# A change to a kernel

A Trainium2 kernel in raw Bass. Each change is traced through the code before it is run; then its result is given, and at the end why.

## The inputs

From the reference program:

~~~python
kernel_name = 'mk_vit_tower_d1_tok_img1024_r4_b172aa'
~~~

The reference program's inputs, by name, type and shape:

~~~text
x: float32 [8, 256, 256, 1]
L0_tok_Wa: float32 [1024, 1]
L0_tok_ba: float32 [1]
L0_tok_Wd1: float32 [3072, 3]
L0_tok_bd1: float32 [3]
L0_tok_Wd2: float32 [12288, 3]
L0_tok_bd2: float32 [3]
L0_tok_Wd3: float32 [49152, 3]
L0_tok_bd3: float32 [3]
L0_attn_A: float32 [64]
L0_attn_Wb: float32 [256, 64]
L0_attn_bb: float32 [64]
L0_attn_Wc: float32 [64, 256]
L0_attn_bc: float32 [256]
L0_attn_Wd: float32 [256, 256]
L0_attn_bd: float32 [256]
L0_attn_Wdelta: float32 [256, 64]
L0_attn_bdelta: float32 [64]
L0_ffn_clip_x: float32 [1]
L0_ffn_clip_down: float32 [1]
L0_ffn_w_gate: float32 [704, 256]
L0_ffn_w_up: float32 [704, 256]
L0_ffn_w_down: float32 [256, 704]
~~~

## The kernel

This version passes the check below. Parts that the changes do not touch are left out, as marked.

~~~python
from contextlib import ExitStack
import concourse.bass as bass
from concourse import mybir
def build_tower(nc, x, dot_weights, mixer_weights, channel_params, row_params, gate_rows, up_rows, down_rows, out):
    fp32, bf16, i16 = mybir.dt.float32, mybir.dt.bfloat16, mybir.dt.int16
    ALU, ACT, AX = mybir.AluOpType, mybir.ActivationFunctionType, mybir.AxisListType
    P = 128
    IMAGES, T, C, _ = x.shape
    HALVES = 2
    B = IMAGES // HALVES
    S = P // B
    R = T // S
    CH = C // P
    HID = P // 2
    INTER = down_rows.shape[2] - HID
    NT = INTER // P
    REST = INTER - NT * P
    TILES = NT + 1
    BLK = 512
    NBLK = HALVES * P * R // BLK
    TPB = BLK // P
    PAIR = B // 2 * T
    QMAX = 127.0
    EPS = 1e-5
    NW = 10
    A_, V_, H_, D_ = range(4)
    REF_ORDER = (H_, V_, D_)
    with ExitStack() as ctx:
# ... lines 29 to 32 left out
        class Arena:
            def __init__(self, name, floats):
                self.tensor, self.floats, self.at = sb(name, [P, floats]), floats, 0
            def take(self, shape, dt=fp32, size=4):
                n = 1
                for k in shape[1:]:
                    n *= k
                words = n * size // 4
                v = self.tensor[0:shape[0], self.at:self.at + words]
                self.at += words
                assert self.at <= self.floats
                if dt != fp32:
                    v = v.bitcast(dt)
                names = "abcde"[:len(shape) - 1]
                sizes = dict(zip(names, shape[1:]))
                return v.rearrange(f"p ({' '.join(names)}) -> p {' '.join(names)}", **sizes) if len(names) > 1 else v
            def clear(self):
                self.at = 0
        early = Arena("early", R * C // 4 + R * C // 16 + 2 * HALVES * R * C + 2 * (R * C + R * C // 4 + R * C // 16))
        raw = Arena("raw", 3 * TILES * C * 3 // 2)
# ... lines 53 to 65 left out
        xt = early.take([P, HALVES, R, C])
# ... lines 67 to 70 left out
        mixer_w = sb("mixer_w", [P, 2 * CH * HID + CH * C + C])
        wdel_t = mixer_w[:, 0:CH * HID].rearrange("p (a n) -> p a n", a=CH)
        wb_t = mixer_w[:, CH * HID:2 * CH * HID].rearrange("p (a n) -> p a n", a=CH)
        wd_t = mixer_w[:, 2 * CH * HID:2 * CH * HID + CH * C].rearrange("p (a n) -> p a n", a=CH)
        wc_t = mixer_w[:, 2 * CH * HID + CH * C:]
# ... lines 76 to 78 left out
        wg_f = raw.take([P, TILES, C])
        wu_f = raw.take([P, TILES, C])
        wdn_f = raw.take([P, CH, TILES * P])
        bandT = early.take([P, HALVES, 16, P])
        lohi = [early.take([P, 2, R >> n, C >> (n + 1)]) for n in range(3)]
        band = [middle.take([P, HALVES, 4, (R * C) >> (2 * n + 2)]) for n in range(3)]
# ... lines 85 to 94 left out
        vband = [middle.take([P, HALVES, (R * C) >> (2 * n + 2)]) for n in range(3)]
        syn = [early.take([P, 2, R >> n, C >> (n + 1)]) for n in range(3)]
        avg3 = sb("avg3", [P, HALVES, C >> 3])
        rec = [sb("h0", [P, HALVES, R, C])] + [early.take([P, R >> n, C >> n]) for n in (1, 2)]
# ... lines 99 to 104 left out
        xnT = bandT.rearrange("p h n q -> p h (n q)").rearrange("p h (c t) -> p h c t", c=CH)
        acol = sb("acol", [P, 5])
        za = state_mem.take([P, HALVES, PAIR])
        sp = state_mem.take([P, HALVES, PAIR])
        relu = state_mem.take([P, HALVES, PAIR])
        delta = state_mem.take([P, PAIR])
        csum = state_mem.take([P, PAIR])
        alog = state_mem.take([P, HALVES, PAIR])
        eup = state_mem.take([P, HALVES, PAIR])
        edn = state_mem.take([P, HALVES, PAIR])
        bbar = state_mem.take([P, HALVES, PAIR])
        bsh = state_mem.take([P, PAIR])
        hs = state_mem.take([P, PAIR])
        hT = state_mem.take([P, HALVES, PAIR])
        wabs = sb("wabs", [P, 3, TILES])
        wscale = sb("wscale", [P, 3, TILES])
# ... lines 121 to 127 stand in the diff
        wqT = sb("wqT", [P, 36, P], bf16)
        diag = sb("diag", [P, CH, P])
        dn_row = sb("dn_row", [P, C])
        out_row = sb("out_row", [P, C])
# ... lines 132 to 137 left out
        gscale = sb("gscale", [P, 2, TILES])
        state_mem.clear()
        xq_i = state_mem.take([P, HALVES, R, C], i16, 2)
        xq = state_mem.take([P, HALVES, R, C], bf16, 2)
        xqT = state_mem.take([P, NBLK, CH, BLK], bf16, 2)
        NU = NBLK * NT + NBLK // 2
        SIL, UPS = 5, 2
# ... lines 145 to 150 stand in the diff
        ascale = sb("ascale", [P, 1])
        ainv = sb("ainv", [P, 1])
        raw.clear()
        act_i = raw.take([P, NU, BLK], i16, 2)
# ... lines 155 to 161 stand in the diff
        early.clear()
        res = early.take([P, NPAIR, 2 * C])
        bank = [ctx.enter_context(nc.psum_tensor(f"bank{n}", [P, 512], fp32)) for n in range(8)]
        OWN = [4, 0]
        def own(half, k):
            return bank[OWN[half] + k]
        def xq_bank(c):
            return bank[6 + c][:, :].bitcast(bf16)[:, 0:BLK]
        def xqT_of(k, c):
            if k == 0:
                return xqT[:, 0, c, :]
            return xqT[:, k, :, :].rearrange("p c t -> p (c t)").rearrange("p (i c q) -> p c i q", i=TPB, c=CH)[:, c]
# ... lines 174 to 188 left out
        stats_ready, rstd_ready, nmr_ready = sem("stats_ready"), sem("rstd_ready"), sem("nmr_ready")
        xn_ready, xn_late_ready, xnT_psum, xnT_ready = sem("xn_ready"), sem("xn_late_ready"), sem("xnT_psum"), sem("xnT_ready")
        proj_done, relu_ready, sp_ready = sem("proj_done"), sem("relu_ready"), sem("sp_ready")
        delta_ready, bbar_ready = sem("delta_ready"), sem("bbar_ready")
        alog_ready, edn_ready, eup_ready, hT_ready = sem("alog_ready"), sem("edn_ready"), sem("eup_ready"), sem("hT_ready")
# ... lines 194 to 197 left out
        winv_ready, wi_ready, wq_ready = sem("winv_ready"), sem("wi_ready"), sem("wq_ready")
        wqT_ready = sem("wqT_ready")
        wqT_in = [sem(f"wqT_in{kind}") for kind in range(3)]
# ... lines 201 to 214 left out
        class Steps:
            def __init__(self, engine, semaphore):
                self.engine, self.semaphore, self.n = engine, semaphore, 0
            def mark(self, instruction):
                self.n += 1
                instruction.then_inc(self.semaphore, 1)
                return self.n
            def wait(self, n):
                self.engine.wait_ge(self.semaphore, n)
            def link(self, instruction):
                self.wait(self.mark(instruction))
# ... lines 226 to 231 left out
        for u, (t, k0, k1) in enumerate(units):
# ... lines 233 to 235 left out
        UNITS_BY_BLOCK = [sum(1 for _, k0, k1 in units if max(k0, k1 or 0) <= k) for k in range(NBLK)]
        QUANT_ORDER, BLOCK_DONE = [], {}
        for k in range(NBLK):
            if k % 2 == 0:
                QUANT_ORDER.append(unit_of[NT, k])
# ... lines 241 to 252 stand in the diff
        def dve_units(n):
            return n - pool_units(n)
        block = ctx.enter_context(nc.Block())
        @block.sync
        def _(sp_eng):
            xv = x.rearrange("(h b) (s r) c o -> h (b s) r (c o)", h=HALVES, s=S)
            for n, rows in enumerate(FIRST_LOADS):
                if n % 2 == 0:
                    sp_eng.dma_start(xt[:, 0, rows, :], xv[0][:, rows, :]).then_inc(x_in[n], 16)
            sp_eng.dma_start(wT[:, :], dot_weights).then_inc(wT_in, 16)
            sp_eng.dma_start(xt[:, 1, :, :], xv[1]).then_inc(x_in[-1], 16)
            sp_eng.dma_start(bias10[:, :], row_params[0:1, 2 * C:2 * C + NW]).then_inc(rows_sem, 16)
            sp_eng.dma_start(bias_rows[:, :], row_params[0, 0:2 * C].partition_broadcast(P)).then_inc(bias_in, 16)
            sp_eng.dma_start(cols[:, :], channel_params).then_inc(col_in, 16)
            sp_eng.dma_start(wg_f[:, :, :], gate_rows).then_inc(gate_in, 16)
# ... lines 268 to 283 stand in the diff
                for cut in ((slice(0, 2 * C),) if n < NPAIR - 1 else (slice(0, C), slice(C, 2 * C))):
                    if n in POOL_PAIRS:
                        sp_eng.wait_ge(res_ready, POOL_PAIRS.index(n) + 1)
                    else:
# ... lines 288 to 292 left out
        def _(pool):
            seq = Steps(pool, pool_seq)
            seq.mark(nc.gpsimd.memset(ident[:, :], 0.0))
            seq.link(nc.gpsimd.memset(ones[:, :], 1.0))
            nc.gpsimd.affine_select(out=ident[:, :], in_=ident[:, :], compare_op=ALU.not_equal, fill=1.0, base=0,
                                    pattern=[[-1, P]], channel_multiplier=1).then_inc(ident_ready, 1)
            seq.link(nc.gpsimd.affine_select(out=same_image[:, :], in_=ones[:, :], compare_op=ALU.is_ge, fill=0.0,
# ... lines 300 to 303 left out
            seq.link(nc.gpsimd.memset(own_strip[:, :], 0.0))
            for b in range(B):
                step = nc.gpsimd.affine_select(out=own_strip[:, :], in_=own_strip[:, :], compare_op=ALU.not_equal, fill=1.0,
                                               base=-S * b, pattern=[[-1, S]], channel_multiplier=1)
                if b == B - 1:
                    step.then_inc(own_ready, 1)
                else:
# ... lines 311 to 316 stand in the diff
                seq.link(nc.gpsimd.memset(edn[:, half, 0:PAIR:T], 1.0))
            nc.gpsimd.memset(eps[:, :], EPS).then_inc(consts, 1)
            def add_bias(half):
                pool.wait_ge(hT_ready, half + 1)
                for n in range(R // 2):
                    rows = h[:, half, 2 * n:2 * n + 2, :]
# ... lines 323 to 335 stand in the diff
                pool.wait_ge(up_out, m + 1)
                nc.gpsimd.tensor_tensor(act[:, u, :], up_s[:, m % UPS, :], silu[:, u % SIL, :],
                                        ALU.mult).then_inc(pool_act_ready, 1)
# ... lines 339 to 345 left out
        def _(pe):
            def transpose(dst, src, eye):
                return nc.tensor.transpose(dst, src, eye)
            def keep_warm(count, into):
                for _ in range(count):
                    nc.tensor.matmul(into[:, :], ident16[:, :], restart[:, 0:PAIR // 2].bitcast(bf16), start=True, stop=True)
            def spread(dst, column):
                return transpose(dst, column.to_broadcast([P, P]), ident[:, :])
            def haar_level(n):
                rows, width = R >> n, C >> (n + 1)
# ... lines 356 to 361 left out
                src = band[n - 1][:, 1, A_, :].rearrange("p (r c) -> p r c", r=rows)
                dst = own(0, n + 1)[:, 0:2 * rows * width].rearrange("p (b r c) -> p b r c", b=4, c=width)
# ... lines 364 to 367 left out
                for m, ((row, column), eye, to) in enumerate(terms):
                    pixels = src[:, row::2, column::2]
                    count = len(range(4)[to])
                    last = nc.tensor.matmul(dst[:, to, :, :], eye[:, :],
                                            pixels.unsqueeze(1).to_broadcast([P, count, rows // 2, width]),
                                            start=(m == 0), stop=(m == len(terms) - 1), skip_group_check=True)
                last.then_inc(haar_psum, 1)
            def bands_transposed(half, m):
# ... lines 376 to 381 left out
                for n in range(4 * g, 4 * g + 4):
# ... lines 383 to 388 left out
                    last = transpose(own(half, m)[:, (n % 4) * P:(n % 4 + 1) * P], piece, ident[:, :])
                last.then_inc(bT_psum[half], 1)
            def finest_dots(half, m):
# ... lines 392 to 395 left out
                for r in range(4):
                    nc.tensor.matmul(own(half, 0)[:, 0:3 * S], bandT[:, half, 4 * b + r, :],
                                     wT1[:, b, :, r::4], start=(m + r == 0), stop=(m == 2 and r == 3),
                                     skip_group_check=True)
            def coarse_dots(half):
                lg = own(half, 0)
# ... lines 402 to 407 left out
            def logits(half):
# ... lines 409 to 412 left out
                lz = own(half, 0)[:, NW * S:NW * S + NW]
                nc.tensor.matmul(lz, same_image[:, :], part[:, half, :], start=True, stop=False)
                nc.tensor.matmul(lz, ones[0:1, :], bias10[:, :], start=False, stop=True).then_inc(logits_done, 1)
            def down_scales_spread():
                pe.wait_ge(diag_ready, 1)
                pe.wait_ge(mix_added, R // 2)
                for c in range(CH):
                    last = nc.tensor.matmul(own(0, 1)[:, c * P:(c + 1) * P], ones[:, :], diag[:, c, :],
                                            start=True, stop=True)
                last.then_inc(dn_psum, 1)
            def xn_transposed(half, g):
                for c in range(CH):
# ... lines 425 to 433 stand in the diff
            def projections(half):
                if half == 0:
                    pe.wait_ge(mixer_in, 16)
                pe.wait_ge(xnT_ready, 4 * half + 4)
                for k, w in enumerate((wdel_t, wb_t)):
                    for pair in range(2):
                        for c in range(CH):
                            last = nc.tensor.matmul(own(half, k)[pair * HID:(pair + 1) * HID, :], w[:, c, :],
                                                    xnT[:, half, c, :].rearrange("p (r q) -> p r q", r=R)[:, :, pair * HID:(pair + 1) * HID],
                                                    start=(c == 0), stop=(c == CH - 1))
                    last.then_inc(proj_done, 1)
            MIX = [2, 3, 0, 1]
            def mix_direct(half, banks):
                for n in banks:
                    if n == 2:
                        pe.wait_ge(relu_ready, half + 1)
                    if n == 3:
                        pe.wait_ge(bbar_ready, half + 1)
                    for i in range(2):
                        for c in range(CH):
                            nc.tensor.matmul(own(half, MIX[n])[:, i * C:(i + 1) * C], xnT[:, half, c, (2 * n + i) * P:(2 * n + i + 1) * P],
                                             wd_t[:, c, :], start=(i == 0 and c == 0), stop=False,
                                             skip_group_check=True)
            def mix_state(half, banks):
                pe.wait_ge(hT_ready, half + 1)
                for n in banks:
                    for i in range(2):
                        dst = own(half, MIX[n])[:, i * C:(i + 1) * C]
                        for pair in range(2):
                            p = slice(pair * HID, (pair + 1) * HID)
                            last = nc.tensor.matmul(dst[p, :], hT[p, half, 2 * n + i::R], wc_t[p, :], start=False,
                                                    stop=True, skip_group_check=True)
                    last.then_inc(mix_done, 1)
            def first_block_transposed():
                pe.wait_ge(xq_ready, 1)
                for c in range(CH):
                    for i in range(TPB):
                        last = transpose(xq_bank(c)[:, i * P:(i + 1) * P], xq[:, 0, i, c * P:(c + 1) * P], ident16[:, :])
                    last.then_inc(xqT_psum, 1)
            def gate_up(u):
# ... lines 474 to 480 left out
                for kind, done in ((0, gate_done), (1, up_done)):
                    if u >= 3:
                        if kind == 0:
# ... lines 484 to 488 left out
                    if u == 0:
                        pe.wait_ge(wqT_in[kind], 16)
                    dst = bank[2 * (u % 3) + kind]
                    for n, k in enumerate((k0,) if k1 is None else (k0, k1)):
                        for c in range(CH):
                            w = wqT[:, 12 * kind + 2 * t + c, :]
                            if k1 is None:
                                last = nc.tensor.matmul(dst[:, :], w, xqT_of(k, c), start=(c == 0), stop=(c == CH - 1))
                            else:
                                last = nc.tensor.matmul(dst[n * REST:(n + 1) * REST, :], w[:, 0:REST],
                                                        xqT_of(k, c), start=(c == 0), stop=(c == CH - 1))
                    last.then_inc(done, 1)
            wdT = wqT[:, 24:36, :].rearrange("p (c t) n -> p t c n", c=CH)
            def down_tile(n, i, t, start, stop):
                k = 2 * n // TPB
                q = (2 * n + i) % TPB
                rows = slice(0, P) if t < NT else slice((k % 2) * REST, (k % 2 + 1) * REST)
                return nc.tensor.matmul(down_bank(n, i)[:, i * C:(i + 1) * C].rearrange("p (c n) -> p c n", c=CH),
                                        act_q[rows, unit_of[t, k], q * P:(q + 1) * P], wdT[rows, t, :, :],
                                        start=start, stop=stop, skip_group_check=True)
            def down_block(k):
                for m, t in enumerate((NT, *range(NT))):
                    pe.wait_ge(actq_ready, QUANT_ORDER.index(unit_of[t, k]) + 1)
                    for n in range(k * TPB // 2, (k + 1) * TPB // 2):
                        for i in range(2):
                            last = down_tile(n, i, t, start=(m == 0 and i == 0), stop=(m == NT))
                        if m == NT:
                            last.then_inc(down_done, 1)
            def down(n):
                pe.wait_ge(actq_ready, BLOCK_DONE[2 * n // TPB])
                for i in range(2):
                    if (n, i) == (NPAIR - 1, 1):
                        pe.wait_ge(scaled_ready, 1)
                    for t in range(TILES):
                        last = down_tile(n, i, t, start=(t == 0), stop=(t == NT))
                    if i == 1 or n == NPAIR - 1:
                        last.then_inc(down_done, 1)
            pe.wait_ge(ident_ready, 1)
            pe.wait_ge(x_in[0], 16)
            for _ in range(10):
                nc.tensor.matmul(own(0, 0)[:, 0:P], ident[:, :], ident[:, :], start=True, stop=True)
# ... lines 530 to 541 left out
            finest_dots(1, 0)
            haar_level(2)
            finest_dots(1, 1)
            bands_transposed(1, 3)
# ... lines 546 to 562 stand in the diff
            mix_state(1, range(R // 2))
            down_scales_spread()
            pe.wait_ge(xmax_ready, 1)
            keep_warm(WARM_FFN, own(1, 3))
            pe.wait_ge(xtop_ready, 1)
            spread(own(1, 2)[:, 0:P], xtop[:, 0:1]).then_inc(xtops_psum, 1)
            pe.wait_ge(wqT_ready, 1)
            keep_warm(WARM_SCALE, own(1, 3))
# ... lines 571 to 573 left out
            pe.wait_ge(wqT_in[2], 16)
            keep_warm(WARM_DOWN, bank[7])
            pe.wait_ge(atop_ready, 1)
            spread(bank[6][:, 0:P], atop[:, 0:1]).then_inc(atops_psum, 1)
            keep_warm(WARM_SCALE, bank[7])
# ... lines 579 to 583 left out
        def _(sc):
            seq = Steps(sc, act_seq)
            def coefficients():
                sc.wait_ge(col_in, 16)
                seq.mark(nc.scalar.activation(acol[:, 3:4], cols[:, 0:1], ACT.Relu))
                seq.link(nc.scalar.activation(acol[:, 0:1], cols[:, 0:1], ACT.Abs))
                seq.link(nc.scalar.activation(acol[:, 1:2], acol[:, 0:1], ACT.Exp, scale=-1.0))
                nc.scalar.activation(sig[:, 0, :], cols[:, 3:5], ACT.Exp, scale=-1.0).then_inc(clip_e, 1)
                nc.scalar.activation(acol[:, 2:3], acol[:, 1:2], ACT.Ln, bias=1.0).then_inc(acol_parts, 1)
            def bands_out(half, groups):
                for m in groups:
                    sc.wait_ge(bT_psum[half], m + 1)
                    g = GROUP_ORDER[half][m]
                    nc.scalar.activation(bandT[:, half, 4 * g:4 * g + 4, :].rearrange("p n q -> p (n q)"),
                                         own(half, m)[:, :], ACT.Copy).then_inc(bT_ready[half], 1)
            def haar_level_out(n):
                sc.wait_ge(haar_psum, n)
                size = (R * C) >> (2 * n)
                nc.scalar.activation(band[n][:, 1, :, :].rearrange("p b m -> p (b m)"), own(0, n + 1)[:, 0:size],
# ... lines 603 to 611 left out
            def quantise_weights(kind):
                if kind == 0:
                    sc.wait_ge(winv_ready, 1)
                if kind < 2:
                    for t in range(TILES):
                        last = nc.scalar.activation((wg_i, wu_i)[kind][:, t, :], (wg_f, wu_f)[kind][:, t, :], ACT.Copy,
                                                    scale=winv[:, kind, t:t + 1])
                else:
                    for c in range(CH):
                        last = nc.scalar.activation(wdn_i[:, c, :], wdn_f[:, c, :], ACT.Copy, scale=winv[:, 2, c:c + 1])
                last.then_inc(wi_ready, 1)
            def down_scales_out():
                sc.wait_ge(dn_psum, 1)
                nc.scalar.activation(dn_row[:, :], own(0, 1)[:, 0:C], ACT.Copy).then_inc(wqT_ready, 1)
            def inverse_std(norm, half):
                sc.wait_ge(stats_ready, norm * HALVES + half + 1)
                seq.link(nc.scalar.activation(var[:, norm, half, :], stats[:, norm, half, :, 2], ACT.Ln, bias=eps[:, :],
                                              scale=1.0 / C))
                nc.scalar.activation(rstd[:, norm, half, :], var[:, norm, half, :], ACT.Exp, scale=-0.5).then_inc(rstd_ready, 1)
            def normalise(norm, half, rows):
                sc.wait_ge(nmr_ready, norm * HALVES + half + 1)
                for r in rows:
# ... lines 634 to 641 stand in the diff
                        nc.scalar.activation(xnT[:, half, c, 4 * g * P:4 * (g + 1) * P], own(half, k)[:, :],
                                             ACT.Copy).then_inc(xnT_ready, 1)
            def softplus(half):
                sc.wait_ge(proj_done, 2 * half + 1)
                z = own(half, 0)[:, :].rearrange("p (r q) -> p q r", r=R)
                images = lambda v: v[:, half, :].rearrange("p (q r) -> p q r", r=R)
                step = seq.mark(nc.scalar.activation(images(za), z, ACT.Abs, bias=cols[:, 2:3]))
                nc.scalar.activation(images(relu), z, ACT.Relu, bias=cols[:, 2:3]).then_inc(relu_ready, 1)
                seq.wait(step)
                seq.link(nc.scalar.activation(za[:, half, :], za[:, half, :], ACT.Exp, scale=-1.0))
# ... lines 652 to 658 left out
            for n, rows in enumerate(FIRST_LOADS):
                if n % 2:
                    sc.dma_start(xt[:, 0, rows, :], xv[0][:, rows, :]).then_inc(x_in[n], 16)
            nc.scalar.preload_act_table_set("natural_log_exp_and_others")
            sc.wait_ge(own_ready, 1)
            for level, (lo, hi) in enumerate(((0, 3), (3, 6), (6, NW))):
                nc.scalar.activation(strip_mask[:, lo:hi, :], own_strip[:, :].unsqueeze(1).to_broadcast([P, hi - lo, S]),
                                     ACT.Copy, scale=0.5 ** (level + 1)).then_inc(mask_ready, 1)
# ... lines 667 to 672 stand in the diff
            haar_level_out(1)
# ... lines 674 to 693 stand in the diff
            quantise_weights(1)
            quantise_weights(2)
            inverse_std(1, 0)
            normalise(1, 0, range(R))
            inverse_std(1, 1)
            normalise(1, 1, range(LAST_ACT_ROWS))
# ... lines 700 to 706 left out
            for u, (t, k0, k1) in enumerate(units):
# ... lines 708 to 727 left out
        def _(dve):
            seq = Steps(dve, dve_seq)
            tt, ts, stt = nc.vector.tensor_tensor, nc.vector.tensor_scalar, nc.vector.scalar_tensor_tensor
            def analyse_level(n, half):
                rows, width = R >> n, C >> (n + 1)
                lh = lohi[n]
                dst = band[n][:, half, :, :].rearrange("p b (r c) -> p b r c", c=width)
                def across(src, rr):
                    tt(lh[:, 0, rr, :], src[:, rr, 0::2], src[:, rr, 1::2], ALU.add)
                    return seq.mark(tt(lh[:, 1, rr, :], src[:, rr, 0::2], src[:, rr, 1::2], ALU.subtract))
                def down(first, end):
                    for op, lo in ((ALU.subtract, H_), (ALU.add, A_)):
                        for k in range(2):
                            last = tt(dst[:, lo + k, first // 2:end // 2, :], lh[:, k, first:end:2, :],
                                      lh[:, k, first + 1:end:2, :], op)
                    return last
                if n == 0:
                    for loaded, rr in zip(x_in[:-1], FIRST_LOADS):
                        dve.wait_ge(loaded, 16)
                        step = across(xt[:, half, :, :], rr)
                        if rr.stop in (R // 2, R):
                            seq.wait(step)
                            last = down(rr.stop - R // 2, rr.stop)
                else:
                    src = band[n - 1][:, half, A_, :].rearrange("p (r c) -> p r c", r=rows)
                    seq.wait(across(src, slice(0, rows)))
                    last = down(0, rows)
                last.then_inc(bands[half], 1)
                dve.wait_ge(bands[half], n + 1)
            def across_second():
                dve.wait_ge(x_in[-1], 16)
                tt(lohi[0][:, 0, :, :], xt[:, 1, :, 0::2], xt[:, 1, :, 1::2], ALU.add)
                return seq.mark(tt(lohi[0][:, 1, :, :], xt[:, 1, :, 0::2], xt[:, 1, :, 1::2], ALU.subtract))
            def down_second(op, lo):
                dst = band[0][:, 1, :, :].rearrange("p b (r c) -> p b r c", c=C // 2)
                for k in range(2):
                    last = tt(dst[:, lo + k, :, :], lohi[0][:, k, 0::2, :], lohi[0][:, k, 1::2, :], op)
                return last
            def own_strips(half):
                if half == 0:
                    dve.wait_ge(consts, 1)
                    dve.wait_ge(mask_ready, 3)
                    nc.vector.tensor_copy(ident16[:, :], ident[:, :])
                dve.wait_ge(dots_done, half + 1)
                seq.link(tt(picked[:, half, :, :].rearrange("p j s -> p (j s)"), own(half, 0)[:, 0:NW * S],
                            strip_mask[:, :, :].rearrange("p j s -> p (j s)"), ALU.mult))
                nc.vector.tensor_reduce(part[:, half, :], picked[:, half, :, :], AX.X, ALU.add).then_inc(part_ready, 1)
            def shifted_logits(half):
                dve.wait_ge(logits_done, half + 1)
                lz = own(half, 0)[:, NW * S:NW * S + NW]
                l9 = lz[:, 0:9].rearrange("p (l j) -> p l j", j=3)
                seq.mark(ts(zc[:, half, 9:10], lz[:, 9:10], -1.0, None, ALU.mult))
                seq.link(nc.vector.tensor_reduce(top[:, half, :], l9, AX.X, ALU.max))
# ... lines 781 to 786 stand in the diff
                seq.link(nc.vector.tensor_reduce(den[:, half, 0:3], e9, AX.X, ALU.add))
                seq.link(nc.vector.reciprocal(rden[:, half, :], den[:, half, :]))
                seq.link(tt(rscl[:, half, :], rden[:, half, :], level_scale[:, :], ALU.mult))
                tt(wts[:, half, :].rearrange("p (l j) -> p l j", j=3), e9,
                   rscl[:, half, 0:3].unsqueeze(2).to_broadcast([P, 3, 3]), ALU.mult).then_inc(wts_ready, 1)
                dve.wait_ge(wts_ready, half + 1)
                seq.mark(ts(avg3[:, half, :], band[2][:, half, A_, :], rscl[:, half, 3:4], None, ALU.mult))
                seq.link(ts(wneg[:, half, :], wts[:, half, :], -1.0, None, ALU.mult))
            def synthesise_level(n, half):
# ... lines 796 to 800 left out
                for odd, w in enumerate((wts, wneg)):
                    stt(dst[:, 0, odd::2, :], bandv[:, H_, :, :], w[:, half, 3 * n:3 * n + 1], avg, ALU.mult, ALU.add)
                dve.wait_ge(v_ready, 3 * half + 3 - n)
                for odd, w in enumerate((wts, wneg)):
                    step = seq.mark(stt(dst[:, 1, odd::2, :], bandv[:, D_, :, :], w[:, half, 3 * n + 2:3 * n + 3], vert,
                                        ALU.mult, ALU.add))
                seq.wait(step)
                full = rec[n] if n else h[:, half, :, :]
                tt(full[:, :, 0::2], dst[:, 0, :, :], dst[:, 1, :, :], ALU.add)
                seq.link(tt(full[:, :, 1::2], dst[:, 0, :, :], dst[:, 1, :, :], ALU.subtract))
            def moments(norm, half, n):
                last = nc.vector.bn_stats(stats[:, norm, half, 2 * n:2 * n + 2, :].rearrange("p r k -> p (r k)"),
                                          h[:, half, 2 * n:2 * n + 2, :].rearrange("p r c -> p c r"))
                if n == R // 2 - 1:
                    last.then_inc(stats_ready, 1)
            def centre(norm, half):
                dve.wait_ge(rstd_ready, norm * HALVES + half + 1)
                stt(nmr[:, norm, half, :], stats[:, norm, half, :, 1], -1.0, rstd[:, norm, half, :],
                    ALU.mult, ALU.mult).then_inc(nmr_ready, 1)
            def normalise_rows(norm, half, rows):
                dve.wait_ge(nmr_ready, norm * HALVES + half + 1)
# ... lines 822 to 831 stand in the diff
                seq.link(ts(sig[:, 2, :], sig[:, 2, :], 1.0 / QMAX, None, ALU.mult))
            def weight_maxima(kind):
                if kind < 2:
                    dve.wait_ge((gate_in, up_in)[kind], 16)
                    src = (wg_f, wu_f)[kind][:, :, :]
                    dst = wabs[:, kind, :]
                else:
                    dve.wait_ge(down_in, 16)
                    src, dst = wdn_f[:, :, 0:INTER], wabs[:, 2, 0:CH]
# ... lines 841 to 852 stand in the diff
            def clamp_weights(kind):
                dve.wait_ge(wi_ready, kind + 1)
                src, dst = ((wg_i, wg_q), (wu_i, wu_q), (wdn_i, wdn_q))[kind]
                ts(dst[:, :, :], src[:, :, :], QMAX, -QMAX - 1.0, ALU.min, ALU.max).then_inc(wq_ready, 1)
# ... lines 857 to 860 left out
            def state_input(half):
# ... lines 862 to 864 left out
                stt(images(bbar[:, half, :]), own(half, 1)[:, :].rearrange("p (r q) -> p q r", r=R), cols[:, 1:2],
                    images(delta[:, :]), ALU.add, ALU.mult).then_inc(bbar_ready, 1)
            def log_decay(half):
                dve.wait_ge(delta_ready, half + 1)
                seq.link(nc.vector.tensor_tensor_scan(csum[:, :], restart[:, :], delta[:, :], 0.0,
                                                      ALU.mult, ALU.add))
                if half == 0:
                    dve.wait_ge(acol_ready, 1)
                ts(alog[:, half, :], csum[:, :], acol[:, 4:5], -20.0, ALU.mult, ALU.max).then_inc(alog_ready, 1)
            def state(half):
                dve.wait_ge(edn_ready, half + 1)
                dve.wait_ge(bbar_ready, half + 1)
                seq.link(tt(bsh[:, :], bbar[:, half, :], edn[:, half, :], ALU.mult))
                seq.link(nc.vector.tensor_tensor_scan(hs[:, :], restart[:, :], bsh[:, :], 0.0,
                                                      ALU.mult, ALU.add))
                dve.wait_ge(eup_ready, half + 1)
                tt(hT[:, half, :], eup[:, half, :], hs[:, :], ALU.mult).then_inc(hT_ready, 1)
            def add_mix(half, pairs):
                for n in pairs:
                    dve.wait_ge(mix_done, half * R // 2 + n + 1)
                    dve.wait_ge(biased, half * R // 2 + n + 1)
                    rows = h[:, half, 2 * n:2 * n + 2, :].rearrange("p r c -> p (r c)")
                    tt(rows, own(half, (2, 3, 0, 1)[n])[:, :], rows, ALU.add).then_inc(mix_added, 1)
                    dve.wait_ge(mix_added, half * R // 2 + n + 1)
                    moments(1, half, n)
            def maximum(half, k, rows):
                return nc.vector.tensor_reduce(xmax[:, k:k + 1], xn[:, half, rows, :].rearrange("p r c -> p (r c)"), AX.X,
# ... lines 892 to 894 left out
            seq.wait(across_second())
            down_second(ALU.add, A_).then_inc(bands[1], 1)
            own_strips(0)
            down_second(ALU.subtract, H_).then_inc(bands[1], 1)
            shifted_logits(0)
            band_weights(0)
# ... lines 901 to 912 stand in the diff
            synthesise_level(1, 1)
            synthesise_level(0, 1)
            for n in range(R // 2):
# ... lines 916 to 924 stand in the diff
            weight_scales(weight_maxima(2))
            step_size(1)
            log_decay(1)
            state_input(1)
            add_mix(0, (0,))
            state(1)
            clamp_weights(0)
# ... lines 932 to 950 stand in the diff
            dve.wait_ge(xtops_psum, 1)
            seq.link(nc.vector.tensor_reduce(gmax1[:, :], own(1, 2)[:, 0:P], AX.X, ALU.max))
            seq.link(tt(xscale[:, :], gmax1[:, :], sig[:, 2, 0:1], ALU.mult))
            nc.vector.reciprocal(xinv[:, :], xscale[:, :]).then_inc(xinv_ready, 1)
            dve.wait_ge(xinv_ready, 1)
            def quantise_input(k):
                half, g = divmod(k, R // TPB)
                rows = slice(g * TPB, (g + 1) * TPB)
                if k == 1:
                    dve.wait_ge(xqi_ready, 1)
                else:
                    seq.link(ts(xq_i[:, half, rows, :], xn[:, half, rows, :], xinv[:, 0:1], None, ALU.mult))
                ts(xq[:, half, rows, :], xq_i[:, half, rows, :], QMAX, -QMAX - 1.0, ALU.min, ALU.max).then_inc(xq_ready, 1)
            quantise_input(0)
            ts(gscale[:, :, :], wscale[:, 0:2, :], xscale[:, 0:1], None, ALU.mult).then_inc(gscale_ready, 1)
# ... lines 966 to 976 left out
            for u, (t, k0, k1) in enumerate(units):
                if u not in POOL_UNITS:
                    dve.wait_ge(silu_ready, u + 1)
                    dve.wait_ge(up_done, u + 1)
                    stt(act[:, u, :], bank[2 * (u % 3) + 1][:, :], gscale[:, 1, t:t + 1], silu[:, u % SIL, :],
                        ALU.mult, ALU.mult).then_inc(act_ready, 1)
                if u == 0:
# ... lines 984 to 989 stand in the diff
            dve.wait_ge(atops_psum, 1)
            seq.link(nc.vector.tensor_reduce(amax1[:, :], bank[6][:, 0:P], AX.X, ALU.max))
            seq.link(tt(ascale[:, :], amax1[:, :], sig[:, 2, 1:2], ALU.mult))
            nc.vector.reciprocal(ainv[:, :], ascale[:, :]).then_inc(ainv_ready, 1)
            dve.wait_ge(ainv_ready, 1)
            def clamp(u):
                ts(act_q[:, u, :], act_i[:, u, :], QMAX, -QMAX - 1.0, ALU.min, ALU.max).then_inc(actq_ready, 1)
            def residual(n, first, tiles):
                half, g = divmod(n, R // 2)
                cut = slice(first * C, (first + tiles) * C)
                rows = h[:, half, 2 * g:2 * g + 2, :].rearrange("p r c -> p (r c)")[:, cut]
                step = tt(scaled[:, n % 4, cut].rearrange("p (i c) -> p i c", i=tiles),
                          down_bank(n, first)[:, cut].rearrange("p (i c) -> p i c", i=tiles),
                          out_row[:, :].unsqueeze(1).to_broadcast([P, tiles, C]), ALU.mult)
                if n in POOL_PAIRS:
                    step.then_inc(scaled_ready, 1)
                else:
                    seq.link(step)
                    step = tt(res[:, n, cut], scaled[:, n % 4, cut], rows, ALU.add)
                    step.then_inc(dve_res_ready, 1)
# ... lines 1010 to 1017 left out
            for m, u in enumerate(QUANT_ORDER + [None]):
                if u in ROUND_ON_DVE:
                    rounded[u] = seq.mark(ts(act_i[:, u, :], act[:, u, :], ainv[:, 0:1], None, ALU.mult))
                if m:
                    v = QUANT_ORDER[m - 1]
                    if v in rounded:
                        seq.wait(rounded[v])
# ... lines 1025 to 1028 left out
                    if m == BLOCK_DONE[0]:
                        seq.link(ts(out_row[:, :], dn_row[:, :], ascale[:, 0:1], None, ALU.mult))
# ... lines 1031 to 1040 left out
def laid_out(i):
    import numpy as np
    P, C, HID = 128, 256, 64
# ... lines 1044 to 1057 left out
    rows = [np.asarray(i[n]) for n in ("L0_attn_bc", "L0_attn_bd", "L0_tok_bd3", "L0_tok_bd2", "L0_tok_bd1", "L0_tok_ba")]
# ... lines 1059 to 1080 left out
~~~

## The check

Each version is built for the chip and then run in the instruction-level simulator with its race detector on. The run must end, and the outputs must be finite and agree with the reference within bounds. A version can fail by a data race, a semaphore race, a deadlock, NaN or inf, wrong values, a read of memory that it has not written, or a refusal by the build. The simulator fills memory that was never written with NaN and refuses most reads of bytes that still belong to an earlier tile.

## Change 1, to the kernel above

~~~diff
--- before.py
+++ after.py
@@ -121,7 +121,6 @@
         winv = sb("winv", [P, 3, TILES])
         wg_i = raw.take([P, TILES, C], i16, 2)
         wu_i = raw.take([P, TILES, C], i16, 2)
-        wdn_i = raw.take([P, CH, TILES * P], i16, 2)
         wg_q = wg_f[:, 0:TILES // 2, :].rearrange("p t c -> p (t c)").bitcast(bf16).rearrange("p (t c) -> p t c", t=TILES)
         wu_q = wu_f[:, 0:TILES // 2, :].rearrange("p t c -> p (t c)").bitcast(bf16).rearrange("p (t c) -> p t c", t=TILES)
         wdn_q = wdn_f[:, 0:CH // 2, :].rearrange("p a i -> p (a i)").bitcast(bf16).rearrange("p (a i) -> p a i", a=CH)
@@ -145,6 +144,7 @@
         silu = state_mem.take([P, SIL, BLK])
         early.clear()
         act = early.take([P, NU, BLK])
+        wdn_i = early.take([P, CH, TILES * P], i16, 2)
         amax = sb("amax", [P, NU // 2])
         atop = sb("atop", [P, 1])
         amax1 = sb("amax1", [P, 1])
@@ -155,7 +155,7 @@
         up_s = raw.take([P, UPS, BLK])
         middle.clear()
         act_q = middle.take([P, NU, BLK], bf16, 2)
-        WARM_NORM, WARM_PROJECT, WARM_FFN, WARM_DOWN, WARM_SCALE = 10, 4, 11, 16, 3
+        WARM_NORM, WARM_PROJECT, WARM_FFN, WARM_DOWN, WARM_SCALE = 2, 4, 11, 16, 3
         NPAIR = HALVES * R // 2
         state_mem.clear()
         scaled = state_mem.take([P, 4, 2 * C])
@@ -241,12 +241,16 @@
             QUANT_ORDER += [unit_of[t, k] for t in range(NT)]
             BLOCK_DONE[k] = len(QUANT_ORDER)
         ROUND_ON_DVE = QUANT_ORDER[0:6:2] + QUANT_ORDER[7::3]
-        GROUPS = ((0, 1), (1, 0))
+        GROUPS = ((1, 0), (0, 1))
         GROUP_ORDER = ((0, 1, 2, 3), (1, 0, 2, 3))
         LAST_ACT_ROWS = 5
-        ACT_ROWS = (R, R // 2)
+        ACT_ROWS = (R // 2, R - 2)
+        XN_FIRST = (0, ACT_ROWS[0])
+        LATE_FIRST = (0, R - ACT_ROWS[0])
+        XN_ALL, LATE_ALL = sum(ACT_ROWS), HALVES * R - sum(ACT_ROWS)
         POOL_PAIRS = (0, 1, 2, 3)
         BLOCKS_BY_UNIT = 2
+        CLAMP_UNIT = 8
         POOL_UNITS = range(1, NU - 2, 2)
         def pool_units(n):
             return sum(1 for u in range(n) if u in POOL_UNITS)
@@ -268,16 +272,19 @@
             sp_eng.dma_start(wu_f[:, :, :], up_rows).then_inc(up_in, 16)
             sp_eng.dma_start(wdn_f[:, :, :], down_rows).then_inc(down_in, 16)
             sp_eng.dma_start(mixer_w[:, :], mixer_weights).then_inc(mixer_in, 16)
-            for kind, wq in enumerate((wg_q, wu_q, wdn_q)):
+            def weights_transposed(kind):
                 sp_eng.wait_ge(wq_ready, kind + 1)
                 sp_eng.dma_start_transpose(wqT[:, 12 * kind:12 * kind + 12, :],
-                                           wq.rearrange("p a b -> p (a b)")).then_inc(wqT_in[kind], 16)
+                                           (wg_q, wu_q, wdn_q)[kind].rearrange("p a b -> p (a b)")).then_inc(wqT_in[kind], 16)
+            weights_transposed(0)
+            weights_transposed(1)
             for k in range(1, NBLK):
                 half, g = divmod(k, R // TPB)
                 sp_eng.wait_ge(xq_ready, k + 1)
                 sp_eng.dma_start_transpose(xqT[:, k, :, :].rearrange("p c t -> p (c t)").rearrange("p (n q) -> p n q", q=P),
                                            xq[:, half, g * TPB:(g + 1) * TPB, :].rearrange("p r c -> p (r c)")
                                            ).then_inc(xqT_in[k], 16)
+            weights_transposed(2)
             ov = out.rearrange("(h b) (s q r) c -> h q (b s) (r c)", h=HALVES, s=S, r=2)
             on_dve = 0
             for n in range(NPAIR):
@@ -311,6 +318,7 @@
                     seq.link(step)
             for k, scale in enumerate((0.25, 0.0625, 0.015625, 0.015625)):
                 seq.mark(nc.gpsimd.memset(level_scale[:, k:k + 1], scale))
+            seq.mark(nc.gpsimd.memset(wabs[:, 2, CH:TILES], 1.0))
             seq.link(nc.gpsimd.memset(restart[:, :], 1.0))
             seq.link(nc.gpsimd.memset(restart[:, 0:PAIR:T], 0.0))
             for half in range(HALVES):
@@ -323,13 +331,12 @@
                     nc.gpsimd.tensor_tensor(rows, rows, bias.unsqueeze(1).to_broadcast([P, 2, C]),
                                             ALU.add).then_inc(biased, 1)
             pool.wait_ge(bias_in, 16)
-            pool.wait_ge(hT_ready, 1)
+            pool.wait_ge(stats_ready, 1)
             bias = bias_rows[:, 0:C]
             seq.link(nc.gpsimd.tensor_tensor(bias, bias, bias_rows[:, C:2 * C], ALU.add))
             for half in range(HALVES):
-                pool.wait_ge(xn_ready, half * R + ACT_ROWS[half])
-                if half:
-                    pool.wait_ge(xn_late_ready, R - ACT_ROWS[1])
+                pool.wait_ge(xn_ready, XN_FIRST[half] + ACT_ROWS[half])
+                pool.wait_ge(xn_late_ready, LATE_FIRST[half] + R - ACT_ROWS[half])
                 add_bias(half)
             for m, u in enumerate(POOL_UNITS):
                 pool.wait_ge(silu_ready, u + 1)
@@ -425,9 +432,9 @@
                     for i in range(4):
                         r = 4 * g + i
                         if r >= ACT_ROWS[half]:
-                            pe.wait_ge(xn_late_ready, r - ACT_ROWS[half] + 1)
+                            pe.wait_ge(xn_late_ready, LATE_FIRST[half] + r - ACT_ROWS[half] + 1)
                         else:
-                            pe.wait_ge(xn_ready, half * R + r + 1)
+                            pe.wait_ge(xn_ready, XN_FIRST[half] + r + 1)
                         last = transpose(own(half, 2 * g + c)[:, i * P:(i + 1) * P],
                                          xn[:, half, r, c * P:(c + 1) * P], ident[:, :])
                     last.then_inc(xnT_psum, 1)
@@ -546,17 +553,16 @@
             finest_dots(1, 2)
             coarse_dots(1)
             logits(1)
-            pe.wait_ge(stats_ready, 1)
             keep_warm(WARM_NORM, own(0, 3))
             for g in GROUPS[0]:
                 xn_transposed(0, g)
             keep_warm(WARM_PROJECT, own(1, 3))
             projections(0)
-            mix_direct(0, (0, 1))
+            mix_direct(0, (0, 1, 2))
+            keep_warm(WARM_PROJECT, own(1, 3))
             xn_transposed(1, GROUPS[1][0])
-            mix_direct(0, (2,))
+            mix_direct(0, (3,))
             xn_transposed(1, GROUPS[1][1])
-            mix_direct(0, (3,))
             projections(1)
             mix_state(0, range(R // 2))
             mix_direct(1, range(R // 2))
@@ -634,8 +640,9 @@
                     nc.scalar.activation(xn[:, half, r, :], h[:, half, r, :], ACT.Identity,
                                          bias=nmr[:, norm, half, r:r + 1],
                                          scale=rstd[:, norm, half, r:r + 1]).then_inc(xn_ready, 1)
-            def xn_out(half):
-                for m, g in enumerate(GROUPS[half]):
+            def xn_out(half, parts):
+                for m in parts:
+                    g = GROUPS[half][m]
                     for c in range(CH):
                         k = 2 * g + c
                         sc.wait_ge(xnT_psum, 4 * half + 2 * m + c + 1)
@@ -667,6 +674,7 @@
             sc.wait_ge(ident_ready, 1)
             nc.scalar.activation(minus_ident[:, :], ident[:, :], ACT.Copy, scale=-1.0).then_inc(minus_ready, 1)
             bands_out(0, range(4))
+            coefficients()
             bands_out(1, (0,))
             softmax_exp(0)
             scale_vertical(0, (2, 1, 0))
@@ -674,20 +682,21 @@
             bands_out(1, (1, 2))
             haar_level_out(2)
             bands_out(1, (3,))
-            coefficients()
             sc.wait_ge(consts, 1)
             inverse_std(0, 0)
+            normalise(0, 0, range(ACT_ROWS[0] - 1))
             softmax_exp(1)
+            normalise(0, 0, (ACT_ROWS[0] - 1,))
+            xn_out(0, (0,))
             scale_vertical(1, (2, 1))
-            normalise(0, 0, range(2))
+            xn_out(0, (1,))
             scale_vertical(1, (0,))
-            normalise(0, 0, range(2, R))
-            xn_out(0)
             softplus(0)
             inverse_std(0, 1)
-            normalise(0, 1, range(ACT_ROWS[1]))
+            normalise(0, 1, range(R // 2))
             decays(0)
-            xn_out(1)
+            normalise(0, 1, range(R // 2, ACT_ROWS[1]))
+            xn_out(1, (0, 1))
             softplus(1)
             quantise_weights(0)
             decays(1)
@@ -781,6 +790,7 @@
                 tt(zc[:, half, 0:9].rearrange("p (l j) -> p l j", j=3), l9,
                    top[:, half, :].unsqueeze(2).to_broadcast([P, 3, 3]), ALU.subtract).then_inc(z_ready, 1)
             def band_weights(half):
+                (rate, clip_scales)[half]()
                 dve.wait_ge(ez_ready, half + 1)
                 e9 = ez[:, half, 0:9].rearrange("p (l j) -> p l j", j=3)
                 seq.mark(ts(den[:, half, 3:4], ez[:, half, 9:10], 1.0, None, ALU.add))
@@ -822,10 +832,11 @@
                 for r in rows:
                     ts(xn[:, half, r, :], h[:, half, r, :], rstd[:, norm, half, r:r + 1], nmr[:, norm, half, r:r + 1], ALU.mult,
                        ALU.add).then_inc(xn_late_ready, 1)
-            def small_coefficients():
+            def rate():
                 dve.wait_ge(acol_parts, 1)
                 seq.link(tt(acol[:, 4:5], acol[:, 2:3], acol[:, 3:4], ALU.add))
                 ts(acol[:, 4:5], acol[:, 4:5], -1.0, None, ALU.mult).then_inc(acol_ready, 1)
+            def clip_scales():
                 dve.wait_ge(clip_e, 1)
                 seq.link(ts(sig[:, 1, :], sig[:, 0, :], 1.0, None, ALU.add))
                 seq.link(nc.vector.reciprocal(sig[:, 2, :], sig[:, 1, :]))
@@ -841,12 +852,8 @@
                 return seq.mark(nc.vector.tensor_reduce(dst, src, AX.X, ALU.max, apply_absolute_value=True))
             def weight_scales(step):
                 seq.wait(step)
-                for kind, n in ((0, TILES), (1, TILES), (2, CH)):
-                    step = seq.mark(ts(wscale[:, kind, 0:n], wabs[:, kind, 0:n], 1.0 / QMAX, None, ALU.mult))
-                seq.wait(step)
-                for kind, n in ((0, TILES), (1, TILES), (2, CH)):
-                    last = nc.vector.reciprocal(winv[:, kind, 0:n], wscale[:, kind, 0:n])
-                last.then_inc(winv_ready, 1)
+                seq.link(ts(wscale[:, :, :], wabs[:, :, :], 1.0 / QMAX, None, ALU.mult))
+                nc.vector.reciprocal(winv[:, :, :], wscale[:, :, :]).then_inc(winv_ready, 1)
                 for c in range(CH):
                     last = ts(diag[:, c, :], ident[:, :], wscale[:, 2, c:c + 1], None, ALU.mult)
                 last.then_inc(diag_ready, 1)
@@ -901,12 +908,12 @@
             synthesise_level(2, 0)
             synthesise_level(1, 0)
             synthesise_level(0, 0)
-            own_strips(1)
             for n in range(R // 2):
                 moments(0, 0, n)
-            small_coefficients()
+            own_strips(1)
+            centre(0, 0)
+            normalise_rows(0, 0, range(ACT_ROWS[0], R))
             shifted_logits(1)
-            centre(0, 0)
             dve.wait_ge(haar_out, 2)
             band_weights(1)
             synthesise_level(2, 1)
@@ -916,9 +923,9 @@
                 moments(0, 1, n)
             step_size(0)
             centre(0, 1)
-            normalise_rows(0, 1, range(ACT_ROWS[1], R))
             log_decay(0)
             state_input(0)
+            normalise_rows(0, 1, range(ACT_ROWS[1], R))
             state(0)
             weight_maxima(0)
             weight_maxima(1)
@@ -932,19 +939,17 @@
             add_mix(0, (1,))
             add_mix(0, (2, 3))
             clamp_weights(1)
-            clamp_weights(2)
-            add_mix(1, (0,))
             centre(1, 0)
-            add_mix(1, (1, 2, 3))
-            dve.wait_ge(xn_ready, sum(ACT_ROWS) + R)
+            add_mix(1, range(R // 2))
+            dve.wait_ge(xn_ready, XN_ALL + R)
             maximum(0, 0, slice(0, R // 2)).then_inc(xmax_ready, 1)
             centre(1, 1)
             normalise_rows(1, 1, range(LAST_ACT_ROWS, R))
-            dve.wait_ge(xn_late_ready, R - ACT_ROWS[1] + R - LAST_ACT_ROWS)
+            dve.wait_ge(xn_late_ready, LATE_ALL + R - LAST_ACT_ROWS)
             maximum(1, 1, slice(LAST_ACT_ROWS, R)).then_inc(xmax_ready, 1)
             maximum(0, 4, slice(R // 2, R)).then_inc(xmax_ready, 1)
             for k, rows in ((2, slice(0, 3)), (3, slice(3, LAST_ACT_ROWS))):
-                dve.wait_ge(xn_ready, sum(ACT_ROWS) + R + rows.stop)
+                dve.wait_ge(xn_ready, XN_ALL + R + rows.stop)
                 maximum(1, k, rows).then_inc(xmax_ready, 1)
             dve.wait_ge(xmax_ready, 5)
             nc.vector.tensor_reduce(xtop[:, :], xmax[:, :], AX.X, ALU.max).then_inc(xtop_ready, 1)
@@ -984,6 +989,8 @@
                     quantise_input(3)
                 if u % 2 and u >= 3:
                     pair_maximum(u // 2 - 1)
+                if u == CLAMP_UNIT:
+                    clamp_weights(2)
             pair_maximum(NU // 2 - 1)
             dve.wait_ge(amax_ready, NU // 2)
             nc.vector.tensor_reduce(atop[:, :], amax[:, :], AX.X, ALU.max).then_inc(atop_ready, 1)
~~~

### Trace

1. Hunks in order.
 - `wdn_i` moves from arena `raw` to arena `early`, after `act`.
 - `WARM_NORM` goes from 10 to 2.
 - `GROUPS` swaps, `ACT_ROWS` becomes (4, 6), and `XN_FIRST`, `LATE_FIRST`, `XN_ALL`, `LATE_ALL` and `CLAMP_UNIT` are new.
 - Sync queue: the third weight transpose goes behind the `xq` transposes.
 - Pool: a memset of `wabs[:, 2, CH:TILES]`; the bias sum waits on `stats_ready`; `add_bias` gets new counts.
 - PE: new counts in `xn_transposed`, `stats_ready` wait dropped, mixes reordered, one more `keep_warm` into `own(1, 3)`.
 - ACT: `xn_out` takes parts; `coefficients` is earlier; normalise and vertical work interleave.
 - DVE: `rate` and `clip_scales` run inside `band_weights`; `weight_scales` covers whole tensors; `normalise_rows(0, 0, …)` is new; `clamp_weights(2)` moves to u == 8.

2. Sizes. `xnT` splits 16 blocks of 128 into CH chunks of R blocks, and C = 256, so R = 8, NBLK = 4 and CH = 2. The 12 blocks per weight kind give TILES = 6, NT = 5, NU = 22. `early` holds 512 + 128 + 8192 + 5376 = 14208 words. Printed takes: `xt` 4096, `bandT` 4096, `lohi` 2688, `syn` 2688, `rec` 640, which is exactly 14208. After the clear, `act` takes 22*512 = 11264 and `wdn_i` 2*768*2/4 = 768, ending at 12032. The assertion holds with 2176 words spare.

3. Does `wdn_i` at words 11264 to 12031 meet live data? It lies inside `syn[0]` (10880 to 12927), whose printed accesses are in DVE's `synthesise_level`. ACT writes `wdn_i` in `quantise_weights(2)`, after kind 0 waited for `winv_ready`. DVE raises that after `synthesise_level(0, 1)`, whose last operation is linked. `act` ends at 11264, and `res` covers only words 0 to 4095. Disjoint or ordered in each case.

4. Why the old place would matter: `up_s` is at 5632 to 6655 of `raw`, over the old `wdn_i` at 6144. That alias is gone. `up_s` still meets `wu_i`, whose reader `clamp_weights(1)` stays before the input quantisation.

5. Late clamp: `wdn_q` is words 3072 to 3839 of `raw`, under `act_i` units 12 to 14. Could rounding overwrite it before the transpose reads it? PE does `pe.wait_ge(wqT_in[2], 16)` before the spread that raises `atops_psum`; DVE waits for that before producing `ainv`, which the roundings use. The full 16 means the DMA landed, so it has also read its source. The transposes stay on one issuing queue, so the two-stream corruption the Trainium skill describes under DMA is not created.

6. Can the Sync queue stick? `xq_ready` reaches 4 with `quantise_input(3)` at u == 0. Then `wq_ready` reaches 3 at u == 8, and `wi_ready` 3 is raised before the FFN loop. PE asks for `wqT_in[2]` only after its gate/up work. The chain runs forward.

7. Counts for norm 0. ACT raises `xn_ready` by 3 + 1 for half 0, then 4 + 2 for half 1: 4, then 10. DVE raises `xn_late_ready` by 4, then 2: 4, then 6. PE half 0 wants late 1..4 for rows 4..7 and `xn_ready` 1..4 for rows 0..3. Half 1 wants `xn_ready` 5..10 and late 5, 6. Pool wants (4, 4) and (10, 6). `XN_ALL` = 10 and `LATE_ALL` = 6, so norm 1 waits for 18, for 9 late, and for 21 and 23. Every count has its producer, and each semaphore one producing engine. `add_bias` therefore still follows every norm-0 read of `h`.

8. Transpose order: half 0 handles g = 1 (banks 6, 7) then g = 0 (banks 4, 5), raising `xnT_psum` 1..4. `xn_out` uses the same m and g, so waits 1, 2 belong to banks 6, 7 and 3, 4 to banks 4, 5. Half 1 gives 5..8.

9. Cycle check by engine. DVE: `moments(0, 0)`, `own_strips(1)`, `centre(0, 0)`, four late rows, `shifted_logits(1)`, `band_weights(1)`. ACT: `inverse_std(0, 0)`, rows 0..2, `softmax_exp(1)`, row 3, `xn_out` part 0, vertical levels 2 and 1, part 1, level 0, `softplus(0)`. PE finishes `logits(1)` using DVE's `part`, before any `xn` wait. Part 0 needs the late rows, issued before `shifted_logits(1)`; part 1 needs rows 0..3, already issued. `band_weights(1)` needs `softmax_exp(1)`, placed ahead of the verticals. No loop.

10. PE's third mix now precedes half 1's transposes and needs `relu_ready` 1. `softplus(0)` needs only `proj_done` 1, raised just before. The fourth mix needs `bbar_ready` 1: DVE gets there through `step_size(0)`, `centre(0, 1)` and `log_decay(0)`, which need ACT's `softplus(0)` and `inverse_std(0, 1)`. ACT's `decays(0)` then precedes rows 4, 5, and DVE's late rows precede `state(0)`. This resolves too.

11. Removed `stats_ready` wait: can `keep_warm` hit bank 7 while ACT reads `own(0, 3)` in `haar_level_out(2)`? ACT issues that before `bands_out(1, (3,))`, whose `bandT` group feeds the half 1 dots. Those feed `own_strips(1)` and the `part` that `logits(1)` reads. The waits inside those helpers and the body of `coarse_dots` are left out, but the data chain is otherwise printed, and strict FIFO on ACT, as the Trainium skill's PSUM page states, puts the bank 7 read earlier. `ident16` and `restart` are older on the same chain through DVE's `consts` wait.

12. The added `keep_warm` into bank 3: its last reader was `bands_out(1, (3,))`, finished by the same chain, and its next writer is PE itself. Banks 0 and 1 are rewritten after `xn_ready` 5, which follows `centre(0, 1)` and so the read in `shifted_logits(1)`. Bank 4's third mix follows Abs and Relu through `relu_ready`.

13. `xnT` shares `bandT`. ACT overwrites half 0 after `xnT_psum` 1, which PE raises after all its dot products on both halves.

14. New memset: `wabs` columns 2..5 of kind 2 get 1.0; `weight_maxima(2)` fills 0..1. The linked `restart` memset covers the mark, then `consts` follows, and DVE waited on it in `own_strips(0)`. The full-size scale reads no unwritten byte. The wait on kind 2's step exceeds the earlier marks on the same semaphore.

15. `rate` and `clip_scales` are defined before the first call and run once each. `coefficients` needs only `col_in` and sits ahead of ACT's softmax wait, so the `acol_parts` wait is met. Pool's earlier bias sum depends only on its own DMA, `bias_in`.

16. Weighing: the riskiest access is `wdn_i` over `syn[0]` with the clamp as late as u == 8. It closes by `sc.wait_ge(winv_ready, 1)`, by `act` ending at word 11264, and by the `wqT_in[2]` wait before the spread. The dropped PE wait rests on partly hidden waits but a mostly printed data chain. A clean run is forecast.

Verdict before the run: it passes the check (chance of passing: 88 in 100).

### Result

The version passed the check. It also gave the right result on a Trainium2 chip.

## Why change 1 passed

A near version deadlocked:

~~~text
DeadlockException: Deadlock detected!
simulate(): machine quiescent with 5 timeline(s) still parked — deadlock:
  Core 0: PE waits for SP, SP waits for DVE, DVE waits for ACT, ACT waits for PE.
  Core 0: PE is stuck at I-545 (EventSemaphore, just before kernel.py:500): xqT_in1 (Sem165) is 0 and must be >= 16. SP I-70 (DmaTransposeAnt, kernel.py:282) would add 16, but comes 1 instruction after I-68, where SP is stuck.
  Core 0: SP is stuck at I-68 (DmaTransposeAnt, kernel.py:277): wq_ready (Sem159) is 2 and must be >= 3. DVE I-1408 (TensorScalarPtr, kernel.py:860) would add 1, but comes 6 instructions after I-1399, where DVE is stuck.
[cut]
~~~

From that version to this one:

~~~diff
--- before.py
+++ after.py
@@ -273,8 +273,10 @@
             sp_eng.dma_start(wdn_f[:, :, :], down_rows).then_inc(down_in, 16)
             sp_eng.dma_start(mixer_w[:, :], mixer_weights).then_inc(mixer_in, 16)
-            for kind, wq in enumerate((wg_q, wu_q, wdn_q)):
+            def weights_transposed(kind):
                 sp_eng.wait_ge(wq_ready, kind + 1)
                 sp_eng.dma_start_transpose(wqT[:, 12 * kind:12 * kind + 12, :],
-                                           wq.rearrange("p a b -> p (a b)")).then_inc(wqT_in[kind], 16)
+                                           (wg_q, wu_q, wdn_q)[kind].rearrange("p a b -> p (a b)")).then_inc(wqT_in[kind], 16)
+            weights_transposed(0)
+            weights_transposed(1)
             for k in range(1, NBLK):
                 half, g = divmod(k, R // TPB)
@@ -283,4 +285,5 @@
                                            xq[:, half, g * TPB:(g + 1) * TPB, :].rearrange("p r c -> p (r c)")
                                            ).then_inc(xqT_in[k], 16)
+            weights_transposed(2)
             ov = out.rearrange("(h b) (s q r) c -> h q (b s) (r c)", h=HALVES, s=S, r=2)
             on_dve = 0
~~~

The change holds because the Sync queue's order follows the late clamp. `clamp_weights(2)` now runs only at `if u == CLAMP_UNIT:`, inside DVE's FFN loop, and it alone raises `wq_ready` to 3. Sync therefore issues `weights_transposed(2)` after the loop over `range(1, NBLK)`, whose transposes need only `xq_ready`.

The near version kept all three weight transposes in one loop ahead of the `xqT` loop. Its message shows the cycle: SP stands at `wq_ready` 2, needing 3; the `xqT_in[1]` transpose comes one instruction later in SP's program; PE's gate/up work needs `xqT_in1` at 16; DVE is parked six instructions before the clamp and waits for ACT, which waits for PE. The printed message is cut before the ACT and DVE lines, but its first `Core 0` line names all four links.

The deciding rule comes from the code and the message: an engine's program halts at an unmet `wait_ge`, so a wait whose producer depends on later instructions of that same program never ends. The late clamp also needs `wdn_i` kept off the words of the `raw` arena that `up_s` takes, which would cover part of the old place (`up_s` starts at word 5632 and is 1024 words, the old `wdn_i` began at 6144); the new place in `early` does that.

The trace in hindsight. The forecast was right. Step 6 decided it: the `xq` transposes precede the third weight transpose, and `xq_ready` reaches 4 at u == 0, before the clamp at u == 8. Steps 3 and 4 close the moved `wdn_i`, and step 5 the late reuse of `wdn_q`.



Step 6 places PE's `wqT_in[2]` wait after gate/up from the order printed, with the gate/up loop left out. Step 11 rests on hidden waits inside `coarse_dots` and `logits`, as it says. The simulator pass, with its race detector, settles for the simulator the bank 7 access after the dropped `stats_ready` wait; the chip run gave the right result, which is no proof of order on every schedule.

To carry over. When a producer is moved later on one engine, check every queue that waits for it: instructions behind that wait must not be ones the producer itself needs, directly or through other engines.
